# A change to a kernel

A Trainium2 kernel in raw Bass. Each change is traced through the code before it is run; then its result is given, and at the end why.

## The inputs

From the reference program:

~~~python
kernel_name = 'mk_macaron_d1_jaxref_r8_6a0c5b'
_drawn_inputs = setup_inputs
def setup_inputs(seed: int=0):
    np.random.seed(seed)
    _w = jnp.asarray
    def _L0_attn_setup():
        import jax, jax.numpy as jnp
        import numpy as np
        D_MODEL = 128
        NUM_HEADS = 16
        HEAD_DIM = D_MODEL // NUM_HEADS
        key = jax.random.key(seed)
        ks = jax.random.split(key, 9)
        B, S = (2, 256)
        s = 1.0 / np.sqrt(D_MODEL)
        return {'x': jax.random.normal(ks[0], (B, S, D_MODEL), dtype=jnp.float32), 'Wq': jax.random.normal(ks[1], (D_MODEL, D_MODEL), dtype=jnp.float32) * s, 'bq': jnp.zeros((D_MODEL,), dtype=jnp.float32), 'Wk': jax.random.normal(ks[2], (D_MODEL, D_MODEL), dtype=jnp.float32) * s, 'bk': jnp.zeros((D_MODEL,), dtype=jnp.float32), 'Wv': jax.random.normal(ks[3], (D_MODEL, D_MODEL), dtype=jnp.float32) * s, 'bv': jnp.zeros((D_MODEL,), dtype=jnp.float32), 'Wo': jax.random.normal(ks[4], (D_MODEL, D_MODEL), dtype=jnp.float32) * s, 'bo': jnp.zeros((D_MODEL,), dtype=jnp.float32)}
    _L0_attn_in = _L0_attn_setup()
    def _L0_ffn_setup():
        import jax, jax.numpy as jnp
        import numpy as np
        D_MODEL, D_FF, N_EXPERTS, TOP_K = (128, 512, 8, 2)
        BATCH, SEQ = (2, 256)
        key = jax.random.key(seed)
        ks = jax.random.split(key, 10)
        s = 0.02
        return {'x': jax.random.normal(ks[0], (BATCH, SEQ, D_MODEL), jnp.float32), 'Wg': jax.random.normal(ks[1], (D_MODEL, N_EXPERTS), jnp.float32) * s, 'W1': jax.random.normal(ks[2], (N_EXPERTS, D_MODEL, D_FF), jnp.float32) * s, 'b1': jnp.zeros((N_EXPERTS, D_FF), jnp.float32), 'W2': jax.random.normal(ks[3], (N_EXPERTS, D_FF, D_MODEL), jnp.float32) * s, 'b2': jnp.zeros((N_EXPERTS, D_MODEL), jnp.float32), 'Ws1': jax.random.normal(ks[4], (D_MODEL, D_FF), jnp.float32) * s, 'bs1': jnp.zeros((D_FF,), jnp.float32), 'Ws2': jax.random.normal(ks[5], (D_FF, D_MODEL), jnp.float32) * s, 'bs2': jnp.zeros((D_MODEL,), jnp.float32)}
    _L0_ffn_in = _L0_ffn_setup()
    _d = {'L0_attn_x': _L0_attn_in['x'], 'L0_attn_Wq': _L0_attn_in['Wq'], 'L0_attn_bq': _L0_attn_in['bq'], 'L0_attn_Wk': _L0_attn_in['Wk'], 'L0_attn_bk': _L0_attn_in['bk'], 'L0_attn_Wv': _L0_attn_in['Wv'], 'L0_attn_bv': _L0_attn_in['bv'], 'L0_attn_Wo': _L0_attn_in['Wo'], 'L0_attn_bo': _L0_attn_in['bo'], 'L0_ffn_Wg': _L0_ffn_in['Wg'], 'L0_ffn_W1': _L0_ffn_in['W1'], 'L0_ffn_b1': _L0_ffn_in['b1'], 'L0_ffn_W2': _L0_ffn_in['W2'], 'L0_ffn_b2': _L0_ffn_in['b2'], 'L0_ffn_Ws1': _L0_ffn_in['Ws1'], 'L0_ffn_bs1': _L0_ffn_in['bs1'], 'L0_ffn_Ws2': _L0_ffn_in['Ws2'], 'L0_ffn_bs2': _L0_ffn_in['bs2']}
    _x0 = _d['L0_attn_x']
    _d['L0_attn_x'] = jax.random.normal(jax.random.fold_in(jax.random.key(seed), 1), (8, 512, 128), dtype=_x0.dtype)
    del _x0
    return _d
def setup_inputs(seed=0):
    import zlib
    import numpy as np
    out = dict(_drawn_inputs(seed))
    spreads = {'L0_attn_bq': (0.0, 0.724),
     'L0_attn_bk': (0.0, 0.8),
     'L0_attn_bv': (0.0, 0.1),
     'L0_attn_bo': (0.0, 0.1),
     'L0_ffn_b1': (0.0, 0.38),
     'L0_ffn_b2': (0.0, 0.1),
     'L0_ffn_bs1': (0.0, 0.281),
     'L0_ffn_bs2': (0.0, 0.1)}
    factors = {}
    for name, (base, spread) in spreads.items():
        noise = np.random.default_rng([zlib.crc32(name.encode()), seed]).standard_normal(out[name].shape)
        drawn = base * np.exp(spread * noise) if base else spread * noise
        out[name] = jnp.asarray(drawn.astype(out[name].dtype))
    for name, factor in factors.items():
        out[name] = (out[name] * factor).astype(out[name].dtype)
    return out
~~~

## The kernel

This version passes the check below. Parts that the changes do not touch are left out, as marked.

~~~python
from contextlib import ExitStack
import concourse.bass as bass
from concourse import mybir
F32 = mybir.dt.float32
F32R = mybir.dt.float32r
BF16 = mybir.dt.bfloat16
U32 = mybir.dt.uint32
I32 = mybir.dt.int32
ALU = mybir.AluOpType
ACT = mybir.ActivationFunctionType
AX = mybir.AxisListType
P = 128
def wait(eng, sem, value):
    if not isinstance(value, int) or value > 0:
        eng.wait_ge(sem, value)
def exists(k, count):
    return not isinstance(k, int) or 0 <= k < count
# ... lines 18 to 26 left out
def macaron(nc, x_in, Wq, bq, Wk, bk, Wv, bv, Wo, bo, Wg, W1, b1, W2, b2, Ws1, bs1, Ws2, bs2, out):
    BATCH, SEQ, D = x_in.shape
# ... lines 29 to 33 left out
    T = BATCH * SEQ
    NT = T // P
    QT = SEQ // P
    BLK = 512
    SUB = BLK // P
    FC = F // P
    NSH = T // BLK
# ... lines 41 to 47 left out
    R = H // G
# ... lines 49 to 60 left out
    with ctx:
        def sb(name, shape, dt=F32):
            return ctx.enter_context(nc.sbuf_tensor("sb_" + name, shape, dt))
        def sem(name):
            return ctx.enter_context(nc.semaphore(name))
# ... lines 66 to 81 left out
        xn = sb("xn", [P, NT, D])
        bn = sb("bn", [P, 2, 2, QT, 6]); mv = sb("mv", [P, 2, 2, QT, 2])
        vare = sb("vare", [P, 2, QT]); rstd = sb("rstd", [P, 2, 2, QT])
        xT = sb("xT", [P, 2 * NSH, BLK], F32R)
        xT_hi, xT_lo = xT[:, 0:NSH, :], xT[:, NSH:2 * NSH, :]
# ... lines 87 to 100 left out
        x_rows_sb = sb("x_rows", [P, 2, SUB, D])
# ... lines 102 to 107 left out
        yT = sb("yT", [P, 2, BLK]); y_rows = sb("y_rows", [P, 2, SUB, D])
# ... lines 109 to 115 left out
        k_st = xT[:, :, :].rearrange("p (g r) n -> p g r n", r=R)
# ... lines 117 to 123 left out
        ctx_n = sb("ctx_n", [P, QT, D]); ctxT = sb("ctxT", [P, SEQ])
        nmax = sb("nmax", [P, 2, R, QT]); nmax_parts = sb("nmax_parts", [P, 2, R, 2, QT])
        nmaxT = sb("nmaxT", [R * 2 * QT, P], F32R)
        bank = ctx.enter_context(nc.psum_tensor("banks", [P, 8, BLK], F32))
        const_in = sem("const_in"); aside = sem("aside"); x_first = sem("x_first"); x_loaded = sem("x_loaded")
        wg_in = sem("wg_in"); wg_parts = sem("wg_parts")
        pool_const = sem("pool_const"); dve_const = sem("dve_const"); pads_zero = sem("pads_zero")
        out_done = sem("out_done")
        def sems(tag, names):
            return {n: sem(f"{n}_{tag}") for n in names.split()}
        rt, sh, ex = [], [], []
        for f in range(2):
            s = sems(f"route{f}", "stats mv var rstd xn xT_ps xT_hi xT_lo logit_ps logits maths hot count_ps counted "
                                  "rows results gap exp blk filled combined")
            s["picked"] = sem2(f"picked_{f}"); s["scattered"] = sem2(f"scattered_{f}")
            rt.append(s)
            for kind, group in (("shared", sh), ("expert", ex)):
                s = sems(f"{kind}{f}", "h_ps relu h_hi h_lo h_used yT rows_ps rows")
# ... lines 142 to 146 left out
        at = sems("att", "init biased stats mv var rstd xn nmax_parts s_ps s_read st_ps probs pv_ps ctx_raw rden "
                         "nmaxT_ps nmaxT turn_ps turned ctxT_ps ctxT o_ps added v_ps v xT_ps xT q_ps q k_ps k "
                         "qk_z qk_hi")
        kept = sem("kept")
# ... lines 151 to 159 left out
        def pe_turn(pe, s, t, rows, to):
            for j in range(SUB):
                mm = pe.transpose(to[:, j * P:(j + 1) * P], rows[:, j, :], ident[:, :])
            mm.then_inc(s["xT_ps"], 1)
        def pe_turn_all(pe, s, before):
            pe.wait_ge(before["rows"], NEX)
            for t in range(NSH):
                pe.wait_ge(s["xT_lo"], NSH + t - 1)
                pe_turn(pe, s, t, xn[:, SUB * t:SUB * (t + 1), :], bank[:, t % 2, :])
            pe.wait_ge(s["xT_lo"], 2 * NSH)
        def pe_logits(pe, s, o, xT_hi, xT_lo):
            for j in range(SUB):
# ... lines 172 to 184 left out
        def pe_route(pe):
            s = rt[0]
            for t in range(-1, NSH):
                if t + 1 < NSH:
                    pe.wait_ge(s["xn"], SUB * (t + 2))
                    wait(pe, s["xT_lo"], t)
                    pe_turn(pe, s, t + 1, xn[:, SUB * (t + 1):SUB * (t + 2), :], bank[:, (t + 1) % 2, :])
                if t >= 0:
                    pe.wait_ge(s["hot"], t + 1)
                    wait(pe, s["counted"], t)
                    pe_count(pe, s, bank[:, COUNT_BANK, :])
                if t + 1 < NSH:
                    pe.wait_ge(s["xT_lo"], t + 2)
                    wait(pe, s["logits"], t + 1)
                    pe_logits(pe, s, bank[:, LOGIT_BANK, :], xT_hi[:, t + 1, :], xT_lo[:, t + 1, :])
        def pe_blocks(pe, s, count, routed):
# ... lines 201 to 204 left out
            def turn_x(k, par, half):
                pe.wait_ge(s["loaded"][par], 48 * (half + 1))
                wait(pe, s["x_lo"], k)
                for j in range(SUB):
                    mm = pe.transpose(bank[:, T_BANK, j * P:(j + 1) * P], x_rows_sb[:, par, j, :], ident[:, :])
                mm.then_inc(s["x_ps"], 1)
            def hidden(k, par, c):
# ... lines 212 to 216 left out
                else:
                    kk = k if isinstance(k, int) else None
                    at_k = slice(k, k + 1) if kk is not None else bass.ds(k, 1)
# ... lines 220 to 222 left out
                wait(pe, s["h_lo"], FC * (k - 1) + c + 1)
                product(bank[:, H_BANK + c, :], wh, wl, xh, xl, True, True).then_inc(s["h_ps"], 1)
            def output(k, par, c):
# ... lines 226 to 231 left out
                if c == 0:
                    wait(pe, s["yT"], k - 1)
                pe.wait_ge(s["h_lo"], FC * k + c + 1)
                product(bank[:, O_BANK + par, :], wh, wl, h_hi[:, c, :], h_lo[:, c, :],
                        c == 0, c == FC - 1).then_inc(s["h_used"], 1)
            def turn_y(k, par):
                pe.wait_ge(s["yT"], k + 1)
                wait(pe, s["rows"], k)
                for j in range(SUB):
                    mm = pe.transpose(bank[:, Y_BANK, j * P:(j + 1) * P], yT[:, par, j * P:(j + 1) * P], ident[:, :])
                mm.then_inc(s["rows_ps"], 1)
            def body(k, par, half):
                for c in range(FC):
                    if exists(k, count):
                        hidden(k, par, c)
                    if exists(k - 1, count):
                        output(k - 1, 1 - par, c)
                    if c == 1 and routed and exists(k + 1, count):
                        turn_x(k + 1, 1 - par, half + par)
                    if c == 2 and exists(k - 2, count):
# ... lines 252 to 254 left out
            steps(pe, 0, count + 2, 2, count - 2, body)
        def act_turned(act, s, before):
            for t in range(NSH):
                act.wait_ge(s["xT_ps"], before + t + 1)
                act.activation(xT_hi[:, t, :], bank[:, t % 2, :], ACT.Copy).then_inc(s["xT_hi"], 1)
        def act_gates(act, s):
            act.wait_ge(s["counted"], NSH)
            act.activation(gap[:, :], gap[:, :], ACT.Exp).then_inc(s["exp"], 1)
        def act_blocks(act, s, f, count, routed):
            def expert(k):
                at_k = slice(k, k + 1) if isinstance(k, int) else bass.ds(k, 1)
                return act.value_load(blk_e[0:1, at_k], min_val=0, max_val=E - 1)
            def x_hi(k, par):
                act.wait_ge(s["x_ps"], k + 1)
                wait(act, s["h_ps"], FC * (k - 1))
                act.activation(xb_hi[:, par, :], bank[:, T_BANK, :], ACT.Copy).then_inc(s["x_hi"], 1)
            def relu(k, c, e):
                bias = bs1_col[:, c:c + 1] if e is None else b1_col[:, bass.ds(e * FC + c, 1)]
                act.wait_ge(s["h_ps"], FC * k + c + 1)
                act.activation(bank[:, H_BANK + c, :], bank[:, H_BANK + c, :], ACT.Relu, bias=bias)\
                   .then_inc(s["relu"], 1)
            def hi(k, c):
                act.wait_ge(s["relu"], FC * k + c + 1)
                wait(act, s["h_used"], FC * (k - 1) + c + 1)
                act.activation(h_hi[:, c, :], bank[:, H_BANK + c, :], ACT.Copy).then_inc(s["h_hi"], 1)
            def y(k, par):
                e = expert(k) if routed else None
                bias = bs2_col[:, 0:1] if e is None else b2_col[:, bass.ds(e, 1)]
                act.wait_ge(s["h_used"], FC * (k + 1))
                wait(act, s["rows_ps"], k - 1)
                act.activation(yT[:, par, :], bank[:, O_BANK + par, :], ACT.Identity, bias=bias)\
                   .then_inc(s["yT"], 1)
            def body(k, par, half):
                if exists(k, count):
                    e = expert(k) if routed else None
                    for c in range(FC):
                        relu(k, c, e)
                        if c == 1 and routed and exists(k + 1, count):
                            x_hi(k + 1, 1 - par)
                        hi(k, c)
                if exists(k - 1, count):
# ... lines 296 to 299 left out
            steps(act, 0, count + 1, 2, count - 2, body)
        def tile(k, j=0):
            return slice(k + j, k + j + 1) if isinstance(k, int) else bass.ds(k + j, 1)
        def kind(s):
            return 1 if s is at else 0
        def entry(b):
            return slice(b * QT, (b + 1) * QT) if isinstance(b, int) else bass.ds(b * QT, QT)
# ... lines 307 to 311 left out
        def dve_aggregate(dve, s, t, par):
            dve.wait_ge(s["stats"], QT * (t + 1))
            wait(dve, s["xn"], QT * (t - 1))
# ... lines 315 to 317 left out
        def pool_rstd(pool, s, t, par):
            k = kind(s)
            pool.wait_ge(s["mv"], QT * (t + 1))
            wait(pool, s["rstd"], t)
# ... lines 322 to 324 left out
        def dve_norm(dve, s, t, par, to, j):
            k = kind(s)
            if j == 0:
                dve.wait_ge(s["rstd"], t + 1)
            dve.tensor_scalar(to[:, j, :], X[:, tile(t * QT, j), :].rearrange("p o d -> p (o d)"),
                              mv[:, k, par, j, 0:1], rstd[:, k, par, j:j + 1], ALU.subtract, ALU.mult)\
               .then_inc(s["xn"], 1)
# ... lines 332 to 335 left out
        MATHS_ALL = MATHS * NSH
        def dve_top(dve, s, b, o, i):
# ... lines 338 to 341 left out
            elif i == 1:
# ... lines 343 to 346 left out
            elif i == 2:
# ... lines 348 to 351 left out
            elif i == 3:
# ... lines 353 to 355 left out
            elif i == 4:
# ... lines 357 to 360 left out
            elif i == 5:
# ... lines 362 to 364 left out
        def dve_place(dve, s, b, o, i):
# ... lines 366 to 373 left out
            elif i == 1:
# ... lines 375 to 377 left out
            elif i == 2:
                dve.wait_ge(s["maths"], done + 2)
                dve.tensor_reduce(row_f[:, entry(b), :], hot[:, :, :, :], AX.X, ALU.add).then_inc(s["maths"], 1)
            elif i == 3:
                dve.wait_ge(s["maths"], done + 3)
                dve.tensor_copy(row_i[:, entry(b), :], row_f[:, entry(b), :]).then_inc(s["rows"], 1)
        def dve_blocks_of(dve, s):
# ... lines 385 to 390 left out
            dve.wait_ge(s["counted"], NSH)
# ... lines 392 to 403 left out
            dve.tensor_tensor(blk_at[:, :], blk_f[:, :], iota_b[:, :], ALU.add).then_inc(s["blk"], 1)
            then(dve.tensor_tensor(shift[:, :], blocks_upto[:, :], blocks[:, :], ALU.subtract))
            then(dve.tensor_scalar(shift[:, :], shift[:, :], float(BLK), None, ALU.mult))
            then(dve.tensor_tensor(shift[:, :], shift[:, :], region_start[:, :], ALU.subtract))
            then(dve.tensor_tensor(of_expert, wide(iota_e[:, :], 2 * NT, 1),
                                   wide(top_f[:, :, :].rearrange("p t j -> p (t j)"), E, 2), ALU.is_equal))
            then(dve.tensor_tensor(of_expert, of_expert, wide(shift[:, :], 2 * NT, 1), ALU.mult))
            then(dve.tensor_reduce(top_f[:, :, :].rearrange("p t j -> p (t j)"), of_expert, AX.X, ALU.add))
            dve.wait_ge(s["rows"], NSH)
            dve.tensor_tensor(result_i[:, :, :], row_f[:, :, :], top_f[:, :, :], ALU.add).then_inc(s["results"], 1)
        def dve_gates(dve, s):
            dve.wait_ge(s["exp"], 1)
            dve.tensor_scalar(gate[:, 1, :], gap[:, :], 1.0, 2.0, ALU.add, ALU.mult).then_inc(s["gap"], 1)
            dve.wait_ge(s["gap"], 1)
            dve.reciprocal(gate[:, 0, :], gate[:, 1, :]).then_inc(s["gap"], 1)
            dve.wait_ge(s["gap"], 2)
            dve.tensor_tensor(gate[:, 1, :], gate[:, 0, :], gap[:, :], ALU.mult).then_inc(s["gap"], 1)
# ... lines 421 to 431 stand in the diff
                    dve_aggregate(dve, s, t + 2, t % 2)
# ... lines 433 to 441 stand in the diff
                if 0 <= t + 1 < NSH:
                    dve_xT_lo(dve, s, t + 1)
            dve_blocks_of(dve, s)
            dve_gates(dve, s)
        def dve_shared_weights(dve):
            dve.wait_ge(const_in, 16 * LOADS)
            dve.tensor_copy(ws1_hi[:, :, :], ws1_raw.rearrange("d (p c) -> d c p", c=FC)).then_inc(dve_const, 1)
            dve.tensor_copy(ws2_hi[:, :, :].rearrange("p c d -> p (c d)"), ws2_raw).then_inc(dve_const, 1)
            dve.tensor_scalar(bqs_col[:, :], bq_col[:, :], SCALE, None, ALU.mult).then_inc(dve_const, 1)
            dve.wait_ge(dve_const, 8)
            dve.tensor_tensor(ws1_lo[:, :, :], ws1_raw.rearrange("d (p c) -> d c p", c=FC),
                              ws1_hi[:, :, :].bitcast(F32), ALU.subtract).then_inc(dve_const, 1)
            dve.tensor_tensor(ws2_lo[:, :, :].rearrange("p c d -> p (c d)"), ws2_raw,
                              ws2_hi[:, :, :].rearrange("p c d -> p (c d)").bitcast(F32), ALU.subtract)\
               .then_inc(dve_const, 1)
        def dve_xT_lo(dve, s, t, before=0):
            dve.wait_ge(s["xT_hi"], before + t + 1)
            dve.tensor_tensor(xT_lo[:, t, :], bank[:, t % 2, :], xT_hi[:, t, :].bitcast(F32), ALU.subtract)\
               .then_inc(s["xT_lo"], 1)
        def dve_blocks(dve, s, count, routed):
            def w1(k, par, half):
                dve.wait_ge(s["loaded"][par], 48 * (half + 1))
                wait(dve, s["h_ps"], FC * (k - 1))
                dve.tensor_copy(w1_hi[:, par, :, :], w1_raw[:, par, :].rearrange("d (p c) -> d c p", c=FC))\
                   .then_inc(s["w1_hi"], 1)
            def w2(k, par, half):
                dve.wait_ge(s["loaded"][par], 48 * (half + 1))
                wait(dve, s["h_used"], FC * (k - 1))
                dve.tensor_copy(w2_hi[:, par, :, :].rearrange("p c d -> p (c d)"), w2_raw[:, par, :])\
                   .then_inc(s["w2_hi"], 1)
            def x_lo(k, par):
                dve.wait_ge(s["x_hi"], k + 1)
                dve.tensor_tensor(xb_lo[:, par, :], bank[:, T_BANK, :], xb_hi[:, par, :].bitcast(F32), ALU.subtract)\
                   .then_inc(s["x_lo"], 1)
            def h_low(k, c):
                dve.wait_ge(s["h_hi"], FC * k + c + 1)
                dve.tensor_tensor(h_lo[:, c, :], bank[:, H_BANK + c, :], h_hi[:, c, :].bitcast(F32), ALU.subtract)\
                   .then_inc(s["h_lo"], 1)
            def rows(k, par, half):
                dve.wait_ge(s["rows_ps"], k + 1)
                if routed:
                    wait(dve, s["stored"][par], 16 * half)
                    dve.tensor_copy(y_rows[:, par, :, :].rearrange("p s d -> p (s d)"), bank[:, Y_BANK, :])\
                       .then_inc(s["rows"], 1)
                else:
                    at_k = slice(k * SUB, (k + 1) * SUB) if isinstance(k, int) else bass.ds(k * SUB, SUB)
# ... lines 488 to 493 stand in the diff
                        w2(k, par, half)
                    h_low(k, 0)
                    if routed and exists(k + 1, count):
                        w1(k + 1, 1 - par, half + par)
                    h_low(k, 1)
                    if routed and exists(k + 1, count):
                        x_lo(k + 1, 1 - par)
                    h_low(k, 2)
# ... lines 502 to 511 stand in the diff
            steps(dve, 0, count + 2, 2, count - 2, body)
        def dve_combine(dve, s, t, par, half, i):
            e, j = i // QT, i % QT
            if i == 0:
                dve.wait_ge(s["picked"][par], 16 * 2 * QT * (half + 1))
            x = X[:, tile(t * QT, j), :].rearrange("p o d -> p (o d)")
            if e:
                dve.wait_ge(s["combined"], 2 * QT * t + j + 1)
            dve.scalar_tensor_tensor(x, picked[:, par, j, e, :], gate[:, e, tile(t * QT, j)], x,
                                     ALU.mult, ALU.add).then_inc(s["combined"], 1)
            if i == 2 * QT - 1:
                dve.wait_ge(s["combined"], 2 * QT * (t + 1))
        def pool_scatter(pool, f, b, rows):
            s = rt[f]
            if f == 0 and b == 0:
                pool.wait_ge(pads_zero, 16)
            pool.wait_ge(s["rows"], b + 1)
            for t in range(QT):
                for j in range(2):
                    pool.indirect_dma_start(xs, bass.IndirectOffsetOnAxis(ap=row_i[:, QT * b + t, j:j + 1], axis=0),
                                            rows[:, t, :], None).then_inc(s["scattered"][b % 2], 16)
        def pool_route(pool):
            for t in range(-2, NSH + 1):
                if t + 2 < NSH:
                    pool_rstd(pool, rt[0], t + 2, t % 2)
                if t >= 1:
                    pool_scatter(pool, 0, t - 1, xn[:, QT * (t - 1):QT * t, :])
        def pool_weights(pool, s, count):
# ... lines 540 to 548 left out
            def body(k, par, half):
                w2(k, par)
                if exists(k + 1, count):
                    w1(k + 1, 1 - par)
                if s is ex[0] and isinstance(k, int):
                    if k == 0:
                        pool.wait_ge(sh[0]["h_ps"], FC * NSH)
                    g = k if k < 2 else k - count + 4
# ... lines 557 to 563 left out
            steps(pool, 0, count, 2, count - 2, body)
        def pool_gather(pool, f, t):
# ... lines 566 to 570 left out
            wait(pool, s["combined"], 2 * QT * (t - 1))
# ... lines 572 to 576 left out
        def sp_blocks(sp, s, f, count):
            def load(k, par, half):
                at_k = slice(k, k + 1) if isinstance(k, int) else bass.ds(k, 1)
                e = sp.value_load(blk_e[0:1, at_k], min_val=0, max_val=E - 1)
                rows_k = bass.ds(sp.value_load(blk_at[0:1, at_k], min_val=0, max_val=ROWS // BLK - 1) * BLK, BLK)
                wait(sp, s["w1_lo"], k - 1)
                wait(sp, s["w2_lo"], k - 1)
                wait(sp, s["x_ps"], k - 1)
# ... lines 585 to 591 left out
            def store(k, par):
                rows_k = slice(k * BLK, (k + 1) * BLK) if isinstance(k, int) else bass.ds(k * BLK, BLK)
                sp.wait_ge(s["rows"], k + 1)
                alone(sp)
                sp.dma_start(ys[rows_k, :].rearrange("(s p) d -> p s d", p=P), y_rows[:, par, :, :])\
                  .then_inc(s["stored"][par], 16)
            def body(k, par, half):
                if exists(k, count):
                    load(k, par, half)
                if exists(k - 4, count):
                    store(k - 4, par)
            sp.wait_ge(rt[f]["maths"], MATHS_ALL + 2)
            for e in range(E):
                used = sp.value_load(size_i[0:1, e:e + 1], min_val=0, max_val=T)
                sp.dma_start(xs[bass.ds(used + e * REGION, BLK), :], zero_rows).then_inc(rt[f]["filled"], 16)
            sp.wait_ge(rt[f]["blk"], 1)
# ... lines 608 to 615 stand in the diff
        STEPS = G * QT * R
        MISC = {2: ("logit", -2, 0), 36: ("count", -2, 0), 62: ("rT", -1, 0),
                6: ("nmaxT", 0, 1), 10: ("turn", -1, G - 1), 14: ("ctxT", -1, 0), 18: ("o", -1, 0),
                22: ("nmaxT", 0, 2), 26: ("turn", 0, 0), 30: ("v", 1, 0), 34: ("xT", 2, 0),
                38: ("nmaxT", 0, 3), 42: ("turn", 0, 1), 46: ("q", 2, 0), 50: ("k", 2, 0),
                54: ("nmaxT", 1, 0), 58: ("turn", 0, 2)}
        for name, (made, read) in dict(rT=("xT_ps", "xT_lo"), logit=("logit_ps", "logits"),
                                       count=("count_ps", "counted")).items():
            at[name + "_ps"], at[name] = rt[1][made], rt[1][read]
        READ = {"rT": "rT", "logit": "logit", "count": "count", "nmaxT": "nmaxT", "turn": "turned", "ctxT": "ctxT", "o": "added", "v": "v", "xT": "xT", "q": "q", "k": "k"}
        def number(what, b, g):
            return G * b + g + 1 if what in ("nmaxT", "turn") else b + 1
        def present(t, what, db, g):
            return exists(t + db, BATCH)
        def misc_before(t, step):
            keys = sorted(MISC)
            i, u = keys.index(step), t
            while True:
                i -= 1
                if i < 0:
                    i, u = len(keys) - 1, (u - 1 if isinstance(u, int) else t - 1)
                    if isinstance(u, int) and u < FIRST_ROUND:
                        return None
                what, db, g = MISC[keys[i]]
                if present(u, what, db, g):
                    return what, number(what, u + db, g)
# ... lines 642 to 644 left out
        def heads(ap, r, rows):
            return ap[RP * r:RP * r + rows]
        def pe_attention(pe):
            def scores(b, j):
# ... lines 649 to 651 left out
                if j % 2 == 0:
                    wait(pe, at["s_read"], STEPS // 2 * b + j // 2 - 1)
                mm = pe.matmul(bank[:, S_BANK + j % 4, :], q_st[:, g, qt * P:(qt + 1) * P], k_st[:, g, r, :],
# ... lines 655 to 657 left out
            def scores_t(b, s):
# ... lines 659 to 661 left out
                wait(pe, at["probs"], STEPS * b + s - 1)
                pe.matmul(bank[:, ST_BANK + s % 2, :], k_st[:, g, r, kt * P:(kt + 1) * P],
                          q_st[:, g, :], start=True, stop=True).then_inc(at["st_ps"], 1)
            def context(b, par, q):
# ... lines 666 to 669 left out
                if kt == 0:
                    wait(pe, at["ctx_raw"], G * b + g)
                for r in range(R):
                    mm = pe.matmul(heads(bank, r, RP)[:, CTX_BANK, :], v_st[:, par, kt, g * R + r, :],
                                   probs[:, (R * q + r) % RING, :], start=kt == 0, stop=kt == QT - 1)
                mm.then_inc(at["pv_ps"], 1)
            def misc(t, par, step):
                what, db, g = MISC[step]
                b = t + db
                before = misc_before(t, step)
                if before:
                    pe.wait_ge(at[READ[before[0]]], before[1])
                o = bank[:, MISC_BANK, :]
                if what == "rT":
                    pe.wait_ge(rt[1]["xn"], QT * (b + 1))
                    return pe_turn(pe, rt[1], b, xr[:, 1 - par, :, :], o)
                if what == "logit":
                    pe.wait_ge(rt[1]["xT_lo"], b + 1)
                    return pe_logits(pe, rt[1], o, xrT_hi, xrT_lo)
                if what == "count":
                    pe.wait_ge(rt[1]["hot"], b + 1)
                    return pe_count(pe, rt[1], o)
                if what == "nmaxT":
                    pe.wait_ge(at["nmax_parts"], 2 * (G * b + g + 1))
                    mm = pe.transpose(o[0:2 * R * QT, 0:P],
                                      nmax_parts[:, g % 2].rearrange("p r h q -> p (r h q)"), ident[:, :])
                elif what == "turn":
                    pe.wait_ge(at["ctx_raw"], G * b + g + 1)
                    for j in range(QT):
                        mm = pe.transpose(o[:, j * P:(j + 1) * P], ctx_raw[:, j * P:(j + 1) * P], ident[:, :])
                elif what == "ctxT":
                    pe.wait_ge(at["turned"], G * (b + 1))
                    for j in range(QT):
                        mm = pe.transpose(o[:, j * P:(j + 1) * P], ctx_n[:, j, :], ident[:, :])
                elif what == "o":
                    pe.wait_ge(at["ctxT"], b + 1)
                    for j in range(QT):
                        mm = pe.matmul(o[:, j * P:(j + 1) * P], ctxT[:, j * P:(j + 1) * P], wo[:, :],
                                       start=True, stop=True)
                elif what == "v":
                    pe.wait_ge(at["xT"], b + 1)
                    for j in range(QT):
                        mm = pe.matmul(o[:, j * P:(j + 1) * P], xnT[:, j * P:(j + 1) * P], wv[:, :],
                                       start=True, stop=True)
                elif what == "xT":
                    pe.wait_ge(at["xn"], QT * (b + 1))
                    for j in range(QT):
                        mm = pe.transpose(o[:, j * P:(j + 1) * P], xa[:, par, j, :], ident[:, :])
                elif what in ("q", "k"):
                    pe.wait_ge(at["xT"], b + 1)
                    mm = pe.matmul(o, (wq if what == "q" else wk)[:, :], xnT[:, :], start=True, stop=True)
                mm.then_inc(at[what + "_ps"], 1)
            def round_(t, par, half):
                for s in range(STEPS):
# ... lines 724 to 733 left out
                    if s in MISC and present(t, *MISC[s]):
                        misc(t, par, s)
            pe.wait_ge(stack_const, 16 * STACK_CONSTS)
            pe.wait_ge(ex[0]["rows"], NEX)
# ... lines 738 to 741 left out
        def act_attention(act):
            def prob(b, s):
                act.wait_ge(at["st_ps"], STEPS * b + s + 1)
                wait(act, at["pv_ps"], G * QT * b + s // R - 1)
                act.activation(probs[:, s % RING, :], bank[:, ST_BANK + s % 2, :], ACT.Exp).then_inc(at["probs"], 1)
            def context_out(b, g):
                act.wait_ge(at["pv_ps"], QT * (G * b + g + 1))
                wait(act, at["turn_ps"], G * b + g)
                act.activation(ctx_raw[:, :], bank[:, CTX_BANK, :], ACT.Copy).then_inc(at["ctx_raw"], 1)
            def misc(t, par, half, step):
                what, db, g = MISC[step]
                b = t + db
                m = bank[:, MISC_BANK, :]
                act.wait_ge(at[what + "_ps"], number(what, b, g))
                if what == "ctxT":
                    act.activation(ctxT[:, :], m, ACT.Identity, bias=bv_col[:, 0:1]).then_inc(at["ctxT"], 1)
                elif what == "v":
                    v_par = 1 - par
                    act.activation(v_st[:, v_par, :, :, 0:HD].rearrange("p k h d -> p (k h) d"),
                                   m.rearrange("p (kh d) -> p kh d", d=HD), ACT.Copy).then_inc(at["v"], 1)
                elif what == "xT":
                    act.activation(xnT[:, :], m, ACT.Copy).then_inc(at["xT"], 1)
                elif what == "rT":
                    act.activation(xrT_hi, m, ACT.Copy).then_inc(rt[1]["xT_hi"], 1)
                elif what in ("q", "k"):
# ... lines 767 to 772 stand in the diff
            def round_(t, par, half):
                for s in range(STEPS):
                    if s == 4 and exists(t - 1, BATCH):
                        context_out(t - 1, G - 1)
                    if s % (QT * R) == 4 and s > QT * R and exists(t, BATCH):
# ... lines 778 to 785 stand in the diff
            def maxima(b, j):
                g, qt, r = j // (QT * R), j // R % QT, j % R
                dve.wait_ge(at["s_ps"], STEPS // 2 * b + j // 2 + 1)
                slot2 = S_BANK + j % 4 - 1
                dve.tensor_reduce(nmax[:, g % 2, r - 1:r + 1, qt], bank[:, slot2:slot2 + 2, :],
                                  AX.X, ALU.max, negate=True).then_inc(at["s_read"], 1)
            def max_parts(b, g):
                n = G * b + g
                hi, lo = nmax_parts[:, g % 2, :, 0, :], nmax_parts[:, g % 2, :, 1, :]
                dve.wait_ge(at["s_read"], 2 * QT * (n + 1))
                wait(dve, at["nmaxT_ps"], n - 1)
                dve.tensor_copy(hi.bitcast(F32R), nmax[:, g % 2, :, :]).then_inc(at["nmax_parts"], 1)
                dve.wait_ge(at["nmax_parts"], 2 * n + 1)
                dve.tensor_tensor(lo.bitcast(F32R), nmax[:, g % 2, :, :], hi, ALU.subtract)\
                   .then_inc(at["nmax_parts"], 1)
            def misc(t, par, half, step):
                what, db, g = MISC[step]
                b = t + db
                m = bank[:, MISC_BANK, :]
                if what == "rT":
                    dve.wait_ge(rt[1]["xT_hi"], b + 1)
                    dve.tensor_tensor(xrT_lo, m, xrT_hi.bitcast(F32), ALU.subtract).then_inc(rt[1]["xT_lo"], 1)
                elif what == "logit":
                    dve_top(dve, rt[1], b, m, 0)
                elif what == "count":
                    dve_place(dve, rt[1], b, m, 0)
                elif what == "nmaxT":
                    n = G * b + g
                    dve.wait_ge(at["nmaxT_ps"], n + 1)
                    wait(dve, nmax_out, 16 * n)
                    dve.tensor_copy(nmaxT[:, :], m[0:2 * R * QT, 0:P]).then_inc(at["nmaxT"], 1)
                elif what == "turn":
                    n = G * b + g
                    mv4 = m.rearrange("p (q r c) -> p q r c", r=R, c=RP)
                    dve.wait_ge(at["turn_ps"], n + 1)
                    if g == 0:
                        wait(dve, at["ctxT_ps"], b)
                    dve.reciprocal(rden[:, :, :], mv4[:, :, :, HD]).then_inc(at["rden"], 1)
                    dve.wait_ge(at["rden"], n + 1)
                    dve.tensor_tensor(ctx_n[:, :, g * R * HD:(g + 1) * R * HD].rearrange("p q (r d) -> p q r d", d=HD),
                                      mv4[:, :, :, 0:HD],
                                      rden[:, :, :].unsqueeze(3).to_broadcast([P, QT, R, HD]),
                                      ALU.mult).then_inc(at["turned"], 1)
                elif what == "o":
                    dve.wait_ge(at["biased"], b + 1)
                    dve.wait_ge(at["o_ps"], b + 1)
                    at_b = slice(b * QT, (b + 1) * QT) if isinstance(b, int) else bass.ds(b * QT, QT)
                    dve.tensor_tensor(X[:, at_b, :], m.rearrange("p (q d) -> p q d", d=D), X[:, at_b, :],
                                      ALU.add).then_inc(at["added"], 1)
                elif what in ("q", "k"):
                    i = 0 if what == "q" else 1
                    dve.wait_ge(at["qk_hi"], 2 * b + i + 1)
                    dve.tensor_tensor(qk_lo[:, i, :], m, qk_hi[:, i, :].bitcast(F32), ALU.subtract)\
                       .then_inc(at[what], 1)
            def round_(t, par, half):
                for s in range(STEPS):
                    if exists(t + 2, BATCH):
                        if s % 2 and s < 4 * QT:
                            dve_combine(dve, rt[0], t + 2, par, half + 1, s // 2)
# ... lines 845 to 848 left out
                        if 28 <= s < 28 + QT:
                            dve_norm(dve, at, t + 2, par, xa[:, par, :, :], s - 28)
                    if exists(t - 1, BATCH):
# ... lines 852 to 857 left out
                        if 45 <= s < 45 + QT:
                            if s == 45 and exists(t - 3, BATCH):
                                dve.wait_ge(rt[1]["scattered"][1 - par], 16 * 2 * QT * (half - 1 + par))
                                dve.wait_ge(kept, t - 2)
                            dve_norm(dve, rt[1], t - 1, 1 - par, xr[:, 1 - par, :, :], s - 45)
# ... lines 863 to 874 left out
                    if s in MISC and MISC[s][0] in ("nmaxT", "turn", "o", "q", "k", "rT", "logit", "count") and present(t, *MISC[s]):
                        misc(t, par, half, s)
            steps(dve, FIRST_ROUND, ROUNDS, LOOP[0], LOOP[1], round_)
        def pool_attention(pool):
            pool_gather(pool, 0, 0)
            for t in range(FIRST_ROUND, ROUNDS):
                if t > FIRST_ROUND and t + 3 < BATCH:
                    pool_gather(pool, 0, t + 3)
                if t + 2 < BATCH:
                    pool_rstd(pool, at, t + 2, t % 2)
                    x = X[:, QT * (t + 2):QT * (t + 3), :]
                    pool.wait_ge(at["xn"], QT * (t + 3))
# ... lines 887 to 892 left out
                if 0 <= t - 2:
                    pool_scatter(pool, 1, t - 2, xr[:, t % 2, :, :])
                    pool.tensor_copy(xn[:, QT * (t - 2):QT * (t - 1), :], xr[:, t % 2, :, :]).then_inc(kept, 1)
        def sp_attention(sp):
            def stack(b, par, g):
# ... lines 898 to 900 left out
                if not isinstance(b, int) or b > 0:
                    sp.wait_ge(at["st_ps"], STEPS * (b - 1) + QT * R * (g + 1))
                    alone(sp)
                elif g >= 2:
# ... lines 905 to 929 left out
            def round_(t, par, half):
# ... lines 931 to 946 left out
        def _(sp):
# ... lines 948 to 950 left out
            sp.dma_start(X[:, QT:NT, :], x_rows[first:T, :].rearrange("(t p) d -> p t d", p=P)).then_inc(x_loaded, 16)
            column = lambda v: v.rearrange("(p o) -> p o", o=1)
            loads = [(ws1_raw, Ws1), (ws2_raw, Ws2.rearrange("(p c) d -> p (c d)", c=FC)),
                     (bs1_col[:, :], bs1.rearrange("(p c) -> p c", c=FC)), (bs2_col[:, :], column(bs2)),
                     (b1_col[:, :].rearrange("p (e c) -> p e c", c=FC), b1.rearrange("e (p c) -> p e c", c=FC)),
                     (b2_col[:, :], b2.rearrange("e d -> d e")),
                     (wq[:, :], Wq), (wk[:, :], Wk), (wv[:, :], Wv), (wo[:, :], Wo),
                     (bq_col[:, :], column(bq)), (bk_col[:, :], column(bk)), (bv_col[:, :], column(bv)),
                     (bo_rows[:, :], bo.unsqueeze(0).to_broadcast([P, D]))]
            assert len(loads) == LOADS
            for to, of in loads:
                sp.dma_start(to, of, allow_slow_non_contiguous=True).then_inc(const_in, 16)
            sp.wait_ge(dve_const, 1)
            sp.dma_start(xs[PAD:ROWS, :].rearrange("(p s) d -> p s d", p=P),
                         probs[:, 0:4, :].rearrange("p a n -> p (a n)").unsqueeze(1).to_broadcast([P, PAD_BLOCKS * BLK * D // P // 2048, 2048]))\
              .then_inc(pads_zero, 16)
            sp.wait_ge(pads_zero, 16)
            sp_blocks(sp, ex[0], 0, NEX)
            sp_attention(sp)
# ... lines 970 to 975 stand in the diff
        @block.gpsimd
        def _(pool):
            pool.memset(ident[:, :], 0.0).then_inc(pool_const, 1)
            pool.memset(ones_bf[:, :], 1.0).then_inc(pool_const, 1)
            pool.memset(neg_half[:, :], -0.5).then_inc(pool_const, 1)
            pool.iota(iota_e[:, :], [[1, E]], 0, 0, allow_small_or_imprecise_dtypes=True).then_inc(pool_const, 1)
            pool.iota(iota_b[:, :], [[1, NEX]], 0, 0, allow_small_or_imprecise_dtypes=True).then_inc(pool_const, 1)
            pool.wait_ge(pool_const, 5)
            pool.affine_select(out=ident[:, :], in_=ident[:, :], compare_op=ALU.not_equal, fill=1.0,
                               base=0, pattern=[[-1, P]], channel_multiplier=1).then_inc(pool_const, 1)
            pool.affine_select(out=before_bf[:, :], in_=ones_bf[:, :], compare_op=ALU.is_gt, fill=0.0,
                               base=0, pattern=[[1, P]], channel_multiplier=-1).then_inc(pool_const, 1)
            pool_route(pool)
            pool_weights(pool, ex[0], NEX)
            pool_attention(pool)
            pool_weights(pool, ex[1], NEX)
# ... lines 992 to 994 left out
        def _(dve):
            dve.memset(probs[:, 0:4, :], 0.0).then_inc(dve_const, 1)
            dve.memset(probs[:, 4, :], 1.0).then_inc(dve_const, 1)
            dve.memset(scan_one[:, :], 1.0).then_inc(dve_const, 1)
            dve.wait_ge(wg_in, 16)
            dve.tensor_copy(wg_hi[:, :], wg[:, :]).then_inc(wg_parts, 1)
            dve.wait_ge(pool_const, POOL_CONSTS)
            dve.tensor_scalar(region_start[:, :], iota_e[:, :], float(REGION), None, ALU.mult).then_inc(dve_const, 1)
            dve.wait_ge(wg_parts, 1)
            dve.tensor_tensor(wg_lo[:, :], wg[:, :], wg_hi[:, :].bitcast(F32), ALU.subtract).then_inc(wg_parts, 1)
            dve.wait_ge(dve_const, 4)
            dve.tensor_copy(next_row[:, :], region_start[:, :]).then_inc(dve_const, 1)
            dve.wait_ge(dve_const, 5)
            dve.wait_ge(x_first, 16)
            dve_route(dve)
            dve_blocks(dve, sh[0], NSH, False)
            dve_blocks(dve, ex[0], NEX, True)
            dve.tensor_copy(next_row[:, :], region_start[:, :]).then_inc(dve_const, 1)
            dve.wait_ge(dve_const, DVE_CONSTS + 1)
# ... lines 1014 to 1019 stand in the diff
            dve_blocks(dve, sh[1], NSH, False)
        @block.scalar
        def _(act):
            act_turned(act, rt[0], 0)
            act_gates(act, rt[0])
            act.wait_ge(const_in, 16 * LOADS)
            act_blocks(act, sh[0], 0, NSH, False)
            act_blocks(act, ex[0], 0, NEX, True)
            act.wait_ge(dve_const, DVE_CONSTS)
            act.wait_ge(at["init"], G + 2)
            act_attention(act)
            act_gates(act, rt[1])
            act_blocks(act, ex[1], 1, NEX, True)
            act_turned(act, rt[0], NSH)
            act_blocks(act, sh[1], 1, NSH, False)
        @block.tensor
        def _(pe):
# ... lines 1037 to 1039 left out
            pe.wait_ge(rt[0]["counted"], NSH)
            pe.wait_ge(dve_const, DVE_CONSTS)
            pe_blocks(pe, sh[0], NSH, False)
            pe_blocks(pe, ex[0], NEX, True)
            pe_attention(pe)
            pe.wait_ge(rt[1]["counted"], NSH)
            pe_blocks(pe, ex[1], NEX, True)
            pe_turn_all(pe, rt[0], ex[1])
            pe_blocks(pe, sh[1], NSH, False)
# ... lines 1049 to 1070 left out
~~~

## The check

Each version is built for the chip and then run in the instruction-level simulator with its race detector on. The run must end, and the outputs must be finite and agree with the reference within bounds. A version can fail by a data race, a semaphore race, a deadlock, NaN or inf, wrong values, a read of memory that it has not written, or a refusal by the build. The simulator fills memory that was never written with NaN and refuses most reads of bytes that still belong to an earlier tile.

## Change 1, to the kernel above

~~~diff
--- before.py
+++ after.py
@@ -421,11 +421,15 @@
             dve.wait_ge(s["gap"], 3)
         def dve_route(dve):
             s = rt[0]
+            def norm(t):
+                for j in range(QT):
+                    dve_norm(dve, s, t, t % 2, xn[:, SUB * t:SUB * (t + 1), :], j)
             for t in range(-2, NSH + 1):
-                if t == -1:
-                    dve.wait_ge(x_loaded, 16)
                 if t == 2:
                     dve_shared_weights(dve)
+                if t == -1:
+                    norm(0)
+                    dve.wait_ge(x_loaded, 16)
                 if t + 2 < NSH:
                     for j in range(QT):
                         dve_stats(dve, s, t + 2, t % 2, j)
@@ -433,9 +437,8 @@
                 if t >= 1:
                     for i in range(PLACE_STEPS):
                         dve_place(dve, s, t - 1, bank[:, COUNT_BANK, :], i)
-                if 0 <= t + 1 < NSH:
-                    for j in range(QT):
-                        dve_norm(dve, s, t + 1, (t + 1) % 2, xn[:, SUB * (t + 1):SUB * (t + 2), :], j)
+                if 0 <= t and t + 1 < NSH:
+                    norm(t + 1)
                 if 0 <= t < NSH:
                     for i in range(TOP_STEPS):
                         dve_top(dve, s, t, bank[:, LOGIT_BANK, :], i)
@@ -488,6 +491,10 @@
                     xk = X[:, at_k, :]
                     dve.scalar_tensor_tensor(xk, bank[:, Y_BANK, :].rearrange("p (s d) -> p s d", d=D), 0.5, xk,
                                              ALU.mult, ALU.add).then_inc(s["rows"], 1)
+            def combine(k, b, par, half):
+                wait(dve, s["rows"], k - 1)
+                for i in range(2 * QT):
+                    dve_combine(dve, rt[1], b, par, half, i)
             def body(k, par, half):
                 if exists(k, count):
                     if routed:
@@ -502,10 +509,11 @@
                     h_low(k, 3)
                 if exists(k - 2, count):
                     rows(k - 2, par, half - 1)
-                    if s is sh[1]:
-                        dve.wait_ge(s["rows"], k - 1)
-                        for i in range(2 * QT):
-                            dve_combine(dve, rt[1], k - 2, par, half - 1, i)
+                if s is sh[1]:
+                    if not isinstance(k, int) or 1 <= k < count - 1:
+                        combine(k, k - 1, 1 - par, half - 1 + par)
+                    elif k >= count:
+                        combine(k, k - 2, par, half - 1)
             if routed:
                 w1(0, 0, 0)
                 x_lo(0, 0)
@@ -608,8 +616,6 @@
             sp.wait_ge(rt[f]["filled"], 16 * E)
             for p in range(2):
                 sp.wait_ge(rt[f]["scattered"][p], 16 * 2 * NT // 2)
-            if f:
-                sp.wait_ge(kept, NSH)
             steps(sp, 0, count + 4, 4, count, body)
         FIRST_ROUND, ROUNDS = -2, BATCH + 2
         ST_BANK, S_BANK, CTX_BANK, MISC_BANK = 0, 2, 6, 7
@@ -767,6 +773,12 @@
                     i = 0 if what == "q" else 1
                     act.activation(m, m, ACT.Identity, bias=(bqs_col if what == "q" else bk_col)[:, 0:1],
                                    scale=SCALE if what == "q" else 1.0).then_inc(at["qk_z"], 1)
+            def qk_parts(t, step):
+                what, db, g = MISC[step]
+                b = t + db
+                m = bank[:, MISC_BANK, :]
+                if what in ("q", "k"):
+                    i = 0 if what == "q" else 1
                     act.wait_ge(at["qk_z"], 2 * b + i + 1)
                     wait(act, qk_out, 16 * QK_PARTS * b)
                     act.activation(qk_hi[:, i, :], m, ACT.Copy).then_inc(at["qk_hi"], 1)
@@ -778,8 +790,10 @@
                         context_out(t, s // (QT * R) - 1)
                     if exists(t, BATCH):
                         prob(t, s)
-                    if s in MISC and MISC[s][0] in ("ctxT", "v", "xT", "q", "k", "rT") and present(t, *MISC[s]):
-                        misc(t, par, half, s)
+                    if s - 1 in MISC and MISC[s - 1][0] in ("ctxT", "v", "xT", "q", "k", "rT") and present(t, *MISC[s - 1]):
+                        misc(t, par, half, s - 1)
+                    if s - 2 in MISC and present(t, *MISC[s - 2]):
+                        qk_parts(t, s - 2)
             steps(act, FIRST_ROUND, ROUNDS, LOOP[0], LOOP[1], round_)
         TOP_AT, PLACE_AT = (5, 8, 12, 14, 17), (40, 42, 44)
         def dve_attention(dve):
@@ -970,6 +984,7 @@
             sp_blocks(sp, ex[1], 1, NEX)
             for b in range(BATCH):
                 sp.wait_ge(rt[1]["combined"], 2 * QT * (b + 1))
+                sp.wait_ge(sh[1]["rows"], b + 1)
                 sp.dma_start(out_rows[b * SEQ:(b + 1) * SEQ, :].rearrange("(t p) d -> p t d", p=P),
                              X[:, b * QT:(b + 1) * QT, :]).then_inc(out_done, 16)
             sp.wait_ge(out_done, 16 * BATCH)
@@ -1014,6 +1029,7 @@
             dve_attention(dve)
             dve_blocks_of(dve, rt[1])
             dve_gates(dve, rt[1])
+            dve.wait_ge(kept, NSH)
             dve_blocks(dve, ex[1], NEX, True)
             for t in range(NSH):
                 dve_xT_lo(dve, rt[0], t, NSH)
~~~

### Trace

**Step 1. Hunks in order.**
1. `dve_route`: block 0's norm moves ahead of `dve.wait_ge(x_loaded, 16)`. Touches `X`, `mv`, `rstd`, `xn`.
2. The other norms run for `t >= 0` only.
3. `dve_blocks` gains `combine`.
4. For `sh[1]` the combine of block k-1 runs in body k. Touches `X`, `picked`, `gate`, `combined`.
5. `sp_blocks` loses `sp.wait_ge(kept, NSH)`.
6. `act_attention`: q/k is split into `misc` and `qk_parts`.
7. `misc` runs one step later and `qk_parts` two steps later. Touches bank 7, `qk_hi`, `qk_z`.
8. The output DMA also waits on `sh[1]["rows"]`.
9. DVE waits `kept` before `ex[1]`.

Sizes: BATCH = 8, SEQ = 512, NT = 32, QT = SUB = FC = 4, NSH = 8, STEPS = 64, since `v_st` and `turn` use G = R = 4.

**Step 2. Is block 0 in SBUF before `x_loaded`?** The large load is `X[:, QT:NT, :]`, and `norm(0)` reads tiles 0..3. Statistics for block 0 already run at t=-2 on those tiles after `x_first`. `dve_norm` at j=0 waits `rstd` >= 1. Pool's `pool_rstd(0)` waits `mv` >= 4, which the t=-2 trip supplies. At t=-1 DVE normalises 0, then waits `x_loaded`, then takes statistics of block 1. At t=0 `dve_aggregate(2)` waits `xn` >= 4, already issued, and norm(1) follows. The last norm is t=6, block 7. At t=7, `t + 1 < NSH` fails. Counts on `xn` stay at 32 and in order. Slot 0 of `rstd` is rewritten only after `mv` >= 12, which sits behind `xn` >= 4, so the moved read is protected.

**Step 3. Which blocks does the new combine cover?** Bodies k = 0..9.
- k=0: neither branch.
- k=1: b=0, par 0, half-1+par = 0.
- k=2: b=1, par 1, half value 0.
- k=5: b=4, par 0, half value 2.
- k=6: b=5, par 1, half value 2.
- k=7: nothing, as `k < count - 1` fails and k < 8.
- k=8: b=6, par 0, half value 3.
- k=9: b=7, par 1, half value 3.

Each block occurs once and in order, so `combined` waits at `2 * QT * t + j + 1` see the right base. The dynamic loop is bounded by 2 and count-2 = 6, so its k values take the first branch correctly.

**Step 4. Do rows and combine on one X block collide?** For b=0, combine is in body 1 and rows(0) in body 2. The Trainium skill's Vector engine page says that DVE program order alone does not make a read-after-write safe. The i=7 trip ends with `dve.wait_ge(s["combined"], 2 * QT * (t + 1))`, so all eight writes have landed before rows(0) reads. In body 8 rows(6) comes first, and `wait(dve, s["rows"], k - 1)` asks for 7, exactly rows 0..6. Body 9 asks for 8. At k=1 the wait is skipped, and no rows have touched block 0. Sums commute up to rounding, and the second shared FFN gets its input from `xn`, not `X`, so values hold.

**Step 5. Output read.** Block 0 reaches `combined` = 8 before rows(0), so the old wait alone would race. `sp.wait_ge(sh[1]["rows"], b + 1)` closes it. For blocks 6 and 7 `combined` is the later event. Both are waited.

**Step 6. Can the earlier combine hang?** Body 1 waits `picked[0]` >= 128. Pool's gathers follow `pool_weights(ex[1])` and wait `combined` >= 8(t-1). Gathers 0 and 1 need nothing from `sh[1]`, and gather 2 needs combine(0). No ring appears in the printed waits. Pool's final call lines are left out but unchanged.

**Step 7. ACT shift.** Steps with ACT work are 14, 30, 34, 46, 50, 62. They now run at 15, 31, 35, 47, 51, 63, with q/k parts at 48 and 52. None falls past 63. Step 62's `qk_parts` would be 64, but it is rT and has no parts. `qk_z` counts 2b+i+1 remain ordered. Between the bias pass and the copy, only `prob` runs on ACT, in bank 0 or 1. PE may overwrite bank 7 only after `at["q"]`, which DVE increments after `qk_hi`. The bank stays owned.

**Step 8. Does waiting on a later `prob` close a cycle?** PE's misc at 50 waits for q, which needs ACT step 48 and thus scores_t(48). That asks `probs` for items through 46, met earlier. Misc at 54 waits for k, which sits behind ACT's `context_out(t, 2)` at 52. Already scores_t(54) demands prob(52), issued after that same context, so PE must have issued those contexts before. DVE blocks at 46 until ACT 48. PE at an even score j needs only pairs through j-3 read, so with maxima issued in their own step there is room. rT at 62 needs prob(63), whose matmul asks only through prob(61). The exact interleave in lines 724 to 733 and 863 to 874 is left out, so a small doubt stays.

**Step 9. WAR on shifted ACT writes.** `xnT`, `ctxT`, `v_st`, `xrT_hi` are written later than before, always behind `at[what + "_ps"]`. PE finishes matmuls in program order, so older readers precede that increment. New readers wait on `xT`, `ctxT`, `v`, `xT_hi` or `xT_lo`. These hold.

**Step 10. The moved `kept` wait.** Pool's last copy, at t=9, reads `xr[:, 1]` and writes `xn` tiles 28..31. PE reads `xn` in `pe_turn_all` after `ex[1]["rows"]` reaches NEX. Every such increment follows DVE's new wait, so that read is ordered. The other side is `xr`. SP still waits for both `scattered` totals, but these cover only the DMA's reads, not the copy issued after. If `xr` shares bytes with `x_rows_sb` or a raw weight buffer, SP's first loads would race the copy. If it shares with `xb_hi`, ACT's x_hi would too. If it shares with `y_rows` or a buffer that DVE next writes only after this wait, or nothing, DVE's wait is enough. The declaration of `xr` is left out, so this cannot be settled.
Can the wait hang? Pool needs rt[1] `rows` = 8, incremented in DVE's attention, earlier on that queue. It cannot.

**Step 11. Weighing.** The combine reorder, output wait, early norm and ACT shift all close on printed lines. The residual risks are the `xr` placement and the hidden step order. The riskiest new access is rows(b) reading `X` after combine(b), closed by the final `combined` wait. The printed lines show no fault, so a pass is forecast.

Verdict before the run: it passes the check (chance of passing: 77 in 100).

### Result

The version passed the check.

## Why change 1 passed

A near version failed with a data race:

~~~text
RaceCondition: Single-core race (core 0)
WRITE(sb_X) without proper synchronization with prior op READ(sb_X) that updates out_done to 16, but this WRITE only waited on out_done >= 0. The prior op is SDMA packets on HWDGE queue of SP (qSPDynamicHW) engines 0,1,2,3,4,5,6,7,8,9,10,11,12,13,14,15 (#533 on engine 0).
Prior Instruction I-1355 :  SP DMACopy wait:S[combined_route1]>=8 out=[dt.float32@out_0_dram_set:[[128, 128], [16384, 4], [1, 128]]] in=[dt.float32@sb_X_set:[[4096, 128], [128, 4], [1, 128]]] queue=qSPDynamicHW mode=Copy oob_is_err=True cce_op=AluOpType.bypass single_packet=False ant_dge_precooked=True  update:S[out_done]+=16
[cut]
~~~

From that version to this one:

~~~diff
--- before.py
+++ after.py
@@ -985,4 +985,5 @@
             for b in range(BATCH):
                 sp.wait_ge(rt[1]["combined"], 2 * QT * (b + 1))
+                sp.wait_ge(sh[1]["rows"], b + 1)
                 sp.dma_start(out_rows[b * SEQ:(b + 1) * SEQ, :].rearrange("(t p) d -> p t d", p=P),
                              X[:, b * QT:(b + 1) * QT, :]).then_inc(out_done, 16)
~~~

Moving `combine(k, k - 1, ...)` one body earlier breaks the output DMA's old guard. In body 1, combine(0) raises `combined` to 8. Only body 2 runs rows(0), whose `scalar_tensor_tensor` reads and rewrites the same block of `X`. `sp.wait_ge(rt[1]["combined"], 2 * QT * (b + 1))` therefore no longer proves block 0 final. The new `sp.wait_ge(sh[1]["rows"], b + 1)` does, since rows(0) raises that semaphore to 1. For blocks 6 and 7 rows comes first and combine last, so both waits are needed.

The near version differs by that one line. Its message shows the DMA waiting only `S[combined_route1]>=8` and reading `sb_X`, with a later write to `sb_X` not ordered after it. The writer is cut from the message; likely it is rows(0). In the kernel before the change, combine(k - 2) followed rows(k - 2) behind `dve.wait_ge(s["rows"], k - 1)`, so `combined` alone covered both.

The rule comes from the code and the message: where a wait alone guards a read, it must cover the last writer of the bytes read. On a chip the near version could store block 0 without its shared-FFN term (not run).

The trace in hindsight. The forecast was right. Step 5 decided it: it names the output read and the line that closes it, which is exactly what the near version lacks. Step 4 covers the DVE side. Step 7 is false where it says "only `prob` runs on ACT" between bias pass and copy. For k, the bias pass is at step 51 and the copy at 52, and `context_out(t, 2)` also runs at 52; it reads `CTX_BANK`, bank 6, so bank 7 is untouched. Steps 8 and 10 rested partly on left-out lines, and step 6 on the unseen end of the Pool block. The pass settles those doubts in the simulator: no deadlock, and no race through the placement of `xr`. It settles nothing for a chip.

To carry over. When one of two in-place updates of a buffer is moved ahead of the other, recheck every consumer that waited only for the update that used to be last, block by block, including the peeled final blocks where the order differs.
